# A change to a kernel

A Trainium2 kernel in raw Bass. Each change is traced through the code before it is run; then its result is given, and at the end why.

## The inputs

From the reference program:

~~~python
kernel_name = 'mk_flamingo_gated_d2_seqx_r4_3c956f'
~~~

The reference program's inputs, by name, type and shape:

~~~text
x: float32 [4, 512, 512]
ctx_1024: float32 [4, 512, 256]
g_xattn: float32 [2]
g_ffn: float32 [2]
L0_xattn_in_proj_w: float32 [512, 256]
L0_xattn_conv_w: float32 [512, 4]
L0_xattn_conv_b: float32 [512]
L0_xattn_x_proj_w: float32 [48, 512]
L0_xattn_dt_proj_w: float32 [512, 16]
L0_xattn_dt_proj_b: float32 [512]
L0_xattn_A_log: float32 [512, 16]
L0_xattn_D: float32 [512]
L0_ffn_gate_w: float32 [2048, 512]
L0_ffn_gate_b: float32 [2048]
L0_ffn_val_w: float32 [2048, 512]
L0_ffn_val_b: float32 [2048]
L0_ffn_out_w: float32 [512, 2048]
L0_ffn_out_b: float32 [512]
L1_xattn_Wq: float32 [512, 2048]
L1_xattn_Wk: float32 [256, 2048]
L1_xattn_Wv: float32 [256, 2048]
L1_xattn_Wo: float32 [2048, 512]
L1_xattn_gq: float32 [128]
L1_xattn_gk: float32 [128]
L1_ffn_gate_up_proj: float32 [4, 512, 1024]
L1_ffn_down_proj: float32 [4, 512, 512]
~~~

## The kernel

This version passes the check below. Parts that the changes do not touch are left out, as marked.

~~~python
import concourse.bass as bass
from concourse import mybir
from contextlib import ExitStack
F32 = mybir.dt.float32
BF16 = mybir.dt.bfloat16
ALU = mybir.AluOpType
ACT = mybir.ActivationFunctionType
AXX = mybir.AxisListType.X
VE = bass.BassVectorEngine
AE = bass.BassScalarEngine
TE = bass.BassTensorEngine
GE = bass.BassGpSimd
NB, L, DX, DC = 4, 512, 512, 256
NS, DR = 16, 16
HID = 2048
NH, HD = 16, 128
GH = 2
NG = NH // GH
GW = GH * HD
NE, IE = 4, 512
MAGIC = 12582912.0
EPS = 1e-5
NDMA = 140
UW = 18560
# ... lines 25 to 30 left out
        self.ap, self.free = ap, []
class Ring:
    def __init__(self, aps):
        self.slots, self.n = [Slot(a) for a in aps], 0
    def take(self):
        s = self.slots[self.n % len(self.slots)]
        self.n += 1
        free, s.free = s.free, []
        return s, free
class Program:
# ... lines 41 to 50 left out
    def pe(self, f, *args, deps=(), **kw):
        return self.put("pe", f, args, kw, deps)
    def dve(self, f, *args, deps=(), **kw):
        return self.put("dve", f, args, kw, deps)
    def act(self, f, *args, deps=(), **kw):
        return self.put("act", f, args, kw, deps)
    def pool(self, f, *args, deps=(), **kw):
        return self.put("pool", f, args, kw, deps)
    def dma(self, dst, src, deps=(), eng="sp"):
        n = len(self.dmas)
        deps = list(deps)
        if n >= NDMA:
            deps.append(self.dmas[n - NDMA])
        h = self.put(eng, "dma", (dst, src), {}, deps)
        h.sig = True
        h.sem, h.val = n % NDMA, 16 * (n // NDMA + 1)
        self.dmas.append(h)
        return h
    def last(self, *engs):
        return [self.q[e][-1][0] for e in engs if self.q[e]]
# ... lines 71 to 77 left out
    def emit(self, eng, e, esem, dsem):
        seen = {}
        for h, f, args, kw, deps in self.q[eng]:
            need = {}
            for d in deps:
                key = d.eng if d.sem is None else d.sem
# ... lines 84 to 94 left out
def flamingo(nc, A, out):
    ctx = ExitStack()
    with ctx:
        def sb(name, shape, dt=F32):
            return ctx.enter_context(nc.sbuf_tensor("s_" + name, shape, dt))
        P = Program()
# ... lines 101 to 115 stand in the diff
        xpw = sb("xpw", [128, 4, 48])
        dtw = sb("dtw", [16, DX])
        wqg = sb("wqg", [128, 4, HID], BF16)
        wqv = sb("wqv", [128, 4, HID], BF16)
# ... lines 120 to 126 stand in the diff
        dl = sb("dl", [128, 4, L])
        du = sb("du", [128, 4, L])
        M = sb("M", [128, 5120])
        xd = M[0:48, 4200:4712]
        bcs = [sb(f"bc{i}", [128, 2, L]) for i in range(2)]
        st = sb("st", [128, 64])
        U = sb("U", [128, UW])
        banks = [ctx.enter_context(nc.psum_tensor(f"p_{i}", [128, 512], F32)) for i in range(8)]
        ring = first = Ring(banks[4:8])
        Y = Ring(banks[0:4]).slots
# ... lines 137 to 144 left out
        h1 = pool(GE.memset, identf[:], 0.0)
        h1 = pool(GE.affine_select, out=identf[:], in_=identf[:], compare_op=ALU.not_equal, fill=1.0, base=0,
                  pattern=[[-1, 128]], channel_multiplier=1, deps=[h1])
        h_id = pool(GE.tensor_copy, identb[:], identf[:], deps=[h1])
        def load_batch(b, deps=()):
            hx = dma(xr[b % 2][:], A["x"][b].rearrange("(t p) d -> p t d", p=128), deps)
            hc = dma(cT[b % 2][:], A["ctxT"][b].rearrange("(t p) l -> p t l", p=128), deps)
            return hx, hc
        h_ip = dma(ipw[:], A["ipwT"].rearrange("(t p) e -> p t e", p=128))
        loaded = {0: load_batch(0)}
# ... lines 155 to 159 left out
        h_ob = dma(obt[:], A["out_b"].partition_broadcast(128))
# ... lines 161 to 163 left out
        h_ob = dve(VE.tensor_scalar, obt[:], obt[:], gts[:, 2:3], None, ALU.mult, deps=[h_ob, h_th])
        h_gqk = dve(VE.tensor_tensor, gqk[:, 0:1], gqk[:, 0:1], gqk[:, 1:2], ALU.mult, deps=[h_gq, h_gk])
        h_gqk = dve(VE.tensor_scalar, gqk[:, 0:1], gqk[:, 0:1], HD ** -0.5, None, ALU.mult, deps=[h_gqk])
        def rowstat(src, dst, h, tmp):
            a = dve(VE.bn_stats, tmp[:, 0:6], src, deps=h)
            a = dve(VE.bn_aggr, dst, tmp[:, 0:6], deps=[a])
            a = dve(VE.tensor_scalar, dst[:, 1:2], dst[:, 1:2], EPS, None, ALU.add, deps=[a])
            return pool(GE.tensor_tensor, dst[:, 1:2], dst[:, 1:2], mhalf[:, 0:1], ALU.pow, deps=[a, hm])
        def quantize():
# ... lines 173 to 178 stand in the diff
                v = A[name].rearrange("(t p) h -> p t h", p=128)
                hs = []
                for c in range(4):
                    dst = stg[(4 * w + c) % NST]
                    fr = loads[4 * w + c - NST][1] if 4 * w + c >= NST else []
# ... lines 184 to 188 left out
                    ha = act(AE.activation, junk, dst, ACT.Abs, accum_out=wab[:, 4 * w + c:4 * w + c + 1],
                             deps=[hl, ha])
                    hs.append(ha)
                    yield
                hr = dve(VE.tensor_reduce, wab[:, 12 + w:13 + w], wab[:, 4 * w:4 * w + 4], AXX, ALU.add, deps=hs)
                s, fr = ring.take()
                hp = pe(TE.matmul, s.ap[:, 0:1], onesf, wab[:, 12 + w:13 + w], start=True, stop=True,
                        deps=[h01, hr, *fr])
# ... lines 197 to 202 stand in the diff
                for c in range(4):
                    src = stg[(4 * w + c) % NST]
                    if w < 2:
                        dst = (wqg, wqv)[w][:, c, :]
                    else:
                        dst = wqo[:, 4 * c:4 * c + 4, :].rearrange("p t h -> p (t h)")
                    hb = dve(VE.tensor_scalar, dst, src, thr[:, 2 * w + 1:2 * w + 2], None, ALU.is_lt, deps=[ht])
                    hq = dve(VE.scalar_tensor_tensor, dst, src, thr[:, 2 * w:2 * w + 1], dst, ALU.is_gt,
                             ALU.subtract, deps=[hb])
# ... lines 212 to 217 stand in the diff
            hx, hc = loaded[b]
            x, c = xr[b % 2], cT[b % 2]
            xs = M[:, 0:2060].rearrange("p (t l) -> p t l", t=4)
# ... lines 221 to 227 stand in the diff
                s, fr = ring.take()
                for k in range(2):
                    hp = pe(TE.matmul, s.ap[:, :], ipw[:, k, t * 128:(t + 1) * 128], c[:, k, :], start=(k == 0),
                            stop=(k == 1), deps=[h_ip, hc, *fr])
                ha = act(AE.copy, xs[:, t, 3:515], s.ap[:, :], deps=[hp, *old])
# ... lines 233 to 281 left out
            for n in range(NS):
                bs, fr = bring.take()
                hb = [dma(bs.ap[:, i, :], bcd[b, i * NS + n].partition_broadcast(128), [hbc, *fr]) for i in range(2)]
                for g in range(2):
# ... lines 286 to 298 left out
                    h2 = dve(VE.tensor_tensor_scan, hs, a.ap, w.ap, 0.0, ALU.mult, ALU.add, deps=[h1, hmul, *he])
                    a.free.append(h2)
                    yield
                    hmul = dve(VE.tensor_tensor, wv, hs.rearrange("p (t l) -> p t l", t=2), rep(bs.ap[:, 1, :], 2),
                               ALU.mult, deps=[h2, hb[1]])
                    if b:
                        yv = u[:, 2 * g:2 * g + 2, :]
                        hy = dve(VE.tensor_tensor, yv, yv, wv, ALU.add, deps=[hmul, *hys])
                        hys = [*hys[-3:], hy]
                    else:
                        for t in range(2):
                            hy = pe(TE.matmul, Y[2 * g + t].ap[:, :], identf[:], wv[:, t, :], start=(n == 0),
                                    stop=(n == NS - 1), deps=[hmul, h_id])
# ... lines 312 to 318 stand in the diff
                hn = dve(VE.tensor_scalar, M1[:, t, :], x[:, t, :], st[:, 8 * t:8 * t + 1], st[:, 8 * t + 1:8 * t + 2],
                         ALU.subtract, ALU.mult, deps=[hst, *old])
                hzs.append(act(AE.activation, M1[:, t, :], M1[:, t, :], ACT.Silu, deps=[hn]))
            yield
# ... lines 323 to 335 left out
            for lt in range(4):
                s, fr = ring.take()
                for t in range(4):
                    hp = pe(TE.transpose, s.ap[:, t * 128:(t + 1) * 128], M0[:, t, lt * 128:(lt + 1) * 128], identf[:],
                            deps=[*hys, h_id, *fr])
                h1 = dve(VE.scalar_tensor_tensor, x[:, lt, :], s.ap[:, :], gts[:, 0:1], x[:, lt, :], ALU.mult, ALU.add,
# ... lines 342 to 348 stand in the diff
            (U[:, o:o + 1024], 4), (U[:, o + 1024:o + 1536], 2), (U[:, o + 1536:o + 2048], 2),
            (U[:, o + 2048:o + 3072], GH))) for o in (15488, 12288)])
        wv = {n: A[n].rearrange("(k p) n -> p k n", p=128) for n in ("Wq", "Wk", "Wv", "Wo")}
        pend = {}
        def fetch(b, g, deps):
            w, fr = wr.take()
            cs = slice(g * GW, (g + 1) * GW)
            deps = [*deps, *fr]
            hw = [dma(w.ap[1], wv["Wk"][:, :, cs], deps), dma(w.ap[2], wv["Wv"][:, :, cs], deps),
                  dma(w.ap[0], wv["Wq"][:, :, cs], deps), dma(w.ap[3], wv["Wo"][:, g * GH:(g + 1) * GH, :], deps)]
            pend[b, g] = (w, (hw[2], hw[0], hw[1], hw[3]))
        def quant(src, amax, dst, tmp, sc, dep, mul):
            a = dve(VE.tensor_scalar, sc[:, 0:1], amax, mul, EPS, ALU.mult, ALU.max, deps=dep)
            a = dve(VE.reciprocal, sc[:, 1:2], sc[:, 0:1], deps=[a])
            a = dve(VE.tensor_scalar, sc[:, 1:2], sc[:, 1:2], 127.0 * mul, None, ALU.mult, deps=[a])
# ... lines 364 to 432 stand in the diff
                    sv = s.ap[:, 0:256].bitcast(BF16)
                    for k in range(4):
                        hp = pe(TE.transpose, sv[:, k * 128:(k + 1) * 128],
                                hqs.ap[:, (4 * k4 + k) * 128:(4 * k4 + k + 1) * 128], identb[:], deps=[hq, *fr])
                    hc = act(AE.copy, ht_.ap[:, 4 * k4:4 * k4 + 4, :].rearrange("p k t -> p (k t)"), sv,
# ... lines 438 to 499 stand in the diff
            hn = dve(VE.tensor_scalar, tp.ap, x[:, t, :], q[:, 8 * t:8 * t + 1], q[:, 8 * t + 1:8 * t + 2],
                     ALU.subtract, ALU.mult, deps=[hst, *frt, *old])
            def turn():
                s, fr = ring.take()
                for k in range(4):
                    hp = pe(TE.transpose, s.ap[:, k * 128:(k + 1) * 128], tp.ap[:, k * 128:(k + 1) * 128], identf[:],
                            deps=[hn, h_id, *fr])
                tp.free.append(hp)
                hc = act(AE.copy, xT[:, :, t * 128:(t + 1) * 128],
                         s.ap[:, :].rearrange("p (k t) -> p k t", k=4), deps=[hp, *old])
                s.free.append(hc)
                return hc
            return turn
        nr = Ring([U[:, i * GW:(i + 1) * GW] for i in range(4)])
        sqr = Ring([U[:, 1024 + i * 512:1536 + i * 512] for i in range(GH)])
        kT = U[:, 2048:3072].rearrange("p (h t) -> p h t", h=GH)
        V = U[:, 3072:4096].rearrange("p (t n) -> p t n", t=4)
        axT = U[:, 4096:6144].rearrange("p (k t) -> p k t", k=4)
        OT = U[:, 6144:7168].rearrange("p (h t) -> p h t", h=GH)
        Pm = U[:, 7168:9216].rearrange("p (t n) -> p t n", t=4)
        PT = U[:, 9216:11264].rearrange("p (t n) -> p t n", t=4)
# ... lines 521 to 531 stand in the diff
                    for k in range(4):
                        hp = pe(TE.matmul, s.ap[:, :], w.ap[0][:, k, hd * 128:(hd + 1) * 128], axT[:, k, :],
                                start=(k == 0), stop=(k == 3), deps=[*S["hxT"], hw[0], *fr])
                    sq, frs = sqr.take()
                    h1 = act(AE.activation, sq.ap, s.ap[:, :], ACT.Square, deps=[hp, *frs, *S["old"]])
# ... lines 537 to 542 stand in the diff
                s, fr = ring.take()
                for hd in range(GH):
                    sq, h1 = S["sq"][hd]
                    for t in range(4):
                        hp = pe(TE.matmul, s.ap[:, 4 * hd + t:4 * hd + t + 1], sq.ap[:, t * 128:(t + 1) * 128],
                                ones[:], start=True, stop=True, deps=[h1, h0, *fr])
                    sq.free.append(hp)
                S["sq"] = []
                h1 = dve(VE.tensor_scalar, rq, s.ap[:, 0:4 * GH], 1.0 / HD, EPS, ALU.mult, ALU.add,
# ... lines 552 to 558 stand in the diff
                        hp = pe(TE.matmul, s.ap[:, 0:GW], c[:, k, t * 128:(t + 1) * 128], w.ap[1][:, k, :],
                                start=(k == 0), stop=(k == 1), deps=[hcx, hw[1], *fr])
                    nm, frn = nr.take()
                    h1 = act(AE.activation, nm.ap, s.ap[:, 0:GW], ACT.Square, deps=[hp, *frn, *S["old"]])
                    qs = aq[:, 32 + GH * t:32 + GH * t + GH]
                    h2 = dve(VE.tensor_reduce, qs, nm.ap.rearrange("p (h d) -> p h d", h=GH), AXX, ALU.add,
                             deps=[h1, *S["old"]])
                    h3 = dve(VE.tensor_scalar, qs, qs, 1.0 / HD, EPS, ALU.mult, ALU.add, deps=[h2])
                    h4 = pool(GE.tensor_tensor, qs, qs, mhalf[:, 0:GH], ALU.pow, deps=[h3, hm])
                    h5 = dve(VE.tensor_tensor, nm.ap.rearrange("p (h d) -> p h d", h=GH),
                             s.ap[:, 0:GW].rearrange("p (h d) -> p h d", h=GH),
                             qs.unsqueeze(2).to_broadcast([128, GH, HD]), ALU.mult, deps=[h4])
                    s.free.append(h5)
                    S["nk"].append((nm, h5))
                    if t % 2:
                        yield 1
            def turn_k():
# ... lines 576 to 583 stand in the diff
                             deps=[hp, h_gqk, *S["kq"], *S["old"]])
# ... lines 585 to 591 stand in the diff
                        hp = pe(TE.matmul, s.ap[:, 0:GW], c[:, k, t * 128:(t + 1) * 128], w.ap[2][:, k, :],
                                start=(k == 0), stop=(k == 1), deps=[hcx, hw[2], *fr])
                    hc = act(AE.copy, V[:, t, :], s.ap[:, 0:GW], deps=[hp, *S["pv"], *S["old"]])
                    s.free.append(hc)
                    S["hv"].append(hc)
                    if t % 2:
                        yield 1
            def scores(hd):
                mx, sm, rc = (aq[:, 64 + 16 * hd + 4 * i:68 + 16 * hd + 4 * i] for i in range(3))
                out_ = []
                for t in range(4):
# ... lines 603 to 609 left out
                    h2 = act(AE.activation, Pm[:, t, :], s.ap[:, :], ACT.Exp, bias=mx[:, t:t + 1], scale=rqt,
                             accum_out=sm[:, t:t + 1], deps=[h1, *S["pm"], *S["old"]])
                    s.free.append(h2)
                    h3 = dve(VE.reciprocal, rc[:, t:t + 1], sm[:, t:t + 1], deps=[h2])
# ... lines 614 to 617 left out
                S["rq"] = [h2]
                S["lasts"] = hp
            def turn_p():
                S["hpt"] = []
# ... lines 622 to 629 stand in the diff
                    if kt % 2:
                        yield 1
                S["pm"] = [hp]
            def mix(hd):
                s, fr = ring.take()
                for kt in range(4):
                    hp = pe(TE.matmul, s.ap[:, :], V[:, kt, hd * 128:(hd + 1) * 128], PT[:, kt, :],
                            start=(kt == 0), stop=(kt == 3), deps=[S["hpt"][kt], *S["hv"], *fr])
                S["pt"] = [hp]
                hc = act(AE.copy, OT[:, hd, :], s.ap[:, :], deps=[hp, *S["ot"], *S["old"]])
# ... lines 640 to 646 stand in the diff
                        hp = pe(TE.matmul, s.ap[:, :], OT[:, hd, t * 128:(t + 1) * 128], w.ap[3][:, hd, :],
                                start=(hd == 0), stop=(hd == GH - 1), deps=[*ho, hw[3], *fr])
                    h_x[b][t] = dve(VE.scalar_tensor_tensor, x[:, t, :], s.ap[:, :], gts[:, 1:2], x[:, t, :], ALU.mult,
                                    ALU.add, deps=[hp, h_x[b][t], h_th, *S["hxT"]])
                    s.free.append(h_x[b][t])
                    if t % 2:
# ... lines 653 to 707 stand in the diff
                S["pv"] = [mix(1)]
# ... lines 709 to 724 stand in the diff
                        wqo[:, 8 * i:8 * i + 8, :].bitcast(F32).rearrange("p k n -> p (k n)").rearrange(
                            "p (k n) -> p k n", k=4)) for i, w1 in enumerate((wqg, wqv))])
            old_w = P.last("pe")
            x3v = x3d.rearrange("(t j e) d -> e t j d", e=NE, j=128)
# ... lines 729 to 737 left out
            tmp = Ring([M[:, 1024 + i * 512:1536 + i * 512] for i in range(4)])
            state = {}
            def rows(e, bs):
                if e not in state:
                    state[e] = [*xq_.take(), *xTr.take(), [], []]
                    if e < 2:
                        state[e][1] = [*state[e][1], *h_x3[NB - 2 + e]]
                xs, fr, xt, frx, turns, hT = state[e]
                hx = fetch_x(e, xs, fr, bs)
                turns += [layer_T(xs.ap, hx[i], xt.ap, tmp, st, frx, b) for i, b in enumerate(bs)]
# ... lines 748 to 757 left out
        def moe(rows, turn, state, fetch_w, ws):
# ... lines 759 to 764 left out
            for e in range(NE):
# ... lines 766 to 790 left out
                for b in range(NB):
# ... lines 792 to 795 left out
                    h1 = dve(VE.scalar_tensor_tensor, x[:, b, :], s.ap[:, :], gts[:, 3:4], x[:, b, :], ALU.mult, ALU.add,
                             deps=[hp, *hT, h_th])
                    s.free.append(h1)
                    xs.free.append(dma(ov[e, :, b, :], x[:, b, :], [h1]))
                it_read = [hp]
# ... lines 801 to 832 stand in the diff
        block = ctx.enter_context(nc.Block())
        @block.tensor
        def _(e):
            P.emit("pe", e, esem, dsem)
        @block.vector
        def _(e):
            P.emit("dve", e, esem, dsem)
        @block.scalar
        def _(e):
            P.emit("act", e, esem, dsem)
        @block.gpsimd
        def _(e):
            P.emit("pool", e, esem, dsem)
        @block.sync
        def _(e):
            P.emit("sp", e, esem, dsem)
            for d in P.dmas[-NDMA:]:
                e.wait_ge(dsem[d.sem], d.val)
def kernel(**inputs):
    import numpy as np
    import concourse.bacc as bacc
# ... lines 854 to 862 stand in the diff
        "x": i["x"], "ctxT": i["ctx_1024"].transpose(0, 2, 1), "g_xattn": i["g_xattn"], "g_ffn": i["g_ffn"],
        "ipwT": i["L0_xattn_in_proj_w"].T,
        "xpwT": i["L0_xattn_x_proj_w"].T, "dtwT": i["L0_xattn_dt_proj_w"].T,
        "gateT": i["L0_ffn_gate_w"].T, "gate_b": i["L0_ffn_gate_b"], "valT": i["L0_ffn_val_w"].T,
# ... lines 867 to 880 left out
~~~

## The check

Each version is built for the chip and then run in the instruction-level simulator with its race detector on. The run must end, and the outputs must be finite and agree with the reference within bounds. A version can fail by a data race, a semaphore race, a deadlock, NaN or inf, wrong values, a read of memory that it has not written, or a refusal by the build. The simulator fills memory that was never written with NaN and refuses most reads of bytes that still belong to an earlier tile.

## Change 1, to the kernel above

~~~diff
--- before.py
+++ after.py
@@ -101,15 +101,17 @@
         pe, dve, act, pool, dma = P.pe, P.dve, P.act, P.pool, P.dma
         bcd = nc.dram_tensor("bc_scratch", [NB, 2 * NS, L], F32, kind="Internal").ap()
         x3d = nc.dram_tensor("x3_scratch", [NB * L, DX], F32, kind="Internal").ap()
+        brd = nc.dram_tensor("bias_scratch", [128, 1024], BF16, kind="Internal").ap()
         identf = sb("identf", [128, 128])
         identb = sb("identb", [128, 128], BF16)
         ones = sb("ones", [128, 1])
         fq = sb("fq", [128, 128])
         mhalf = sb("mhalf", [128, 16])
-        small = sb("small", [128, 94])
+        small = sb("small", [128, 97])
         Aneg = small[:, 0:64].rearrange("p (t n) -> p t n", t=4)
         cw = small[:, 64:80].rearrange("p (t k) -> p t k", t=4)
         cb, dtb, Dv, gqk = small[:, 80:84], small[:, 84:88], small[:, 88:92], small[:, 92:94]
+        pick = small[:, 94:97]
         gts = sb("gts", [128, 4])
         obt = sb("obt", [128, DX])
         ipw = sb("ipw", [128, 2, DX])
@@ -120,7 +122,7 @@
         wqo = sb("wqo", [128, 16, DX], BF16)
         wab = sb("wab", [128, 16])
         gam = sb("gam", [128, 3])
-        thr = sb("thr", [128, 6])
+        thr = sb("thr", [128, 8])
         xr = [sb(f"x{i}", [128, 4, DX]) for i in range(2)]
         cT = [sb(f"cT{i}", [128, 2, L]) for i in range(2)]
         u = sb("u", [128, 4, L])
@@ -173,6 +175,14 @@
             NST = 7
             stg = [U[:, i * 2048:(i + 1) * 2048] for i in range(NST)]
             junk = U[:, NST * 2048:(NST + 1) * 2048]
+            raw = U[:, 16512:17536]
+            rows, part = (U[:, o:o + 512].bitcast(BF16) for o in (17536, 18048))
+            hz = pool(GE.memset, raw, 0.0)
+            h_raw = []
+            for ch in range(4):
+                for i, name in enumerate(("gate_b", "val_b")):
+                    h_raw.append(dma(raw[32 * ch:32 * ch + 9, 512 * i:512 * i + 512],
+                                     A[name][512 * ch:512 * ch + 512].partition_broadcast(9), [hz]))
             ha = None
             loads, tot = [], []
             for w, name in enumerate(("gateT", "valT", "outT")):
@@ -197,6 +207,10 @@
                 hg = dve(VE.tensor_scalar, gam[:, w:w + 1], s.ap[:, 0:1], 1.0 / (DX * HID), EPS, ALU.mult, ALU.max,
                          deps=[hp])
                 s.free.append(hg)
+                if w < 2:
+                    hgs = dve(VE.reciprocal, thr[:, 6 + w:7 + w], gam[:, w:w + 1], deps=[hg])
+                    hbr = dve(VE.tensor_scalar, raw[:, 512 * w:512 * w + 512], raw[:, 512 * w:512 * w + 512],
+                              thr[:, 6 + w:7 + w], None, ALU.mult, deps=[hgs, *h_raw])
                 ht = dve(VE.tensor_scalar, thr[:, 2 * w:2 * w + 1], gam[:, w:w + 1], 0.5, None, ALU.mult, deps=[hg])
                 ht = dve(VE.tensor_scalar, thr[:, 2 * w + 1:2 * w + 2], gam[:, w:w + 1], -0.5, None, ALU.mult,
                          deps=[hg])
@@ -212,6 +226,19 @@
                     loads[4 * w + c][1].append(hq)
                     tot.append(hq)
                     yield
+                if w == 1:
+                    h1 = act(AE.copy, part, raw, deps=[hbr])
+                    yield
+                    h2 = dve(VE.tensor_scalar, rows, part, pick[:, 0:1], None, ALU.mult, deps=[h1, h_gq])
+                    h3 = dve(VE.tensor_tensor, raw, raw, part, ALU.subtract, deps=[h1])
+                    h1 = act(AE.copy, part, raw, deps=[h3, h2])
+                    yield
+                    h2 = dve(VE.scalar_tensor_tensor, rows, part, pick[:, 1:2], rows, ALU.mult, ALU.add,
+                             deps=[h1, h2])
+                    h3 = dve(VE.tensor_tensor, raw, raw, part, ALU.subtract, deps=[h1, h3])
+                    h2 = dve(VE.scalar_tensor_tensor, rows, raw, pick[:, 2:3], rows, ALU.mult, ALU.add,
+                             deps=[h2, h3])
+                    quantize.rows = dma(brd, rows, [h2])
             quantize.done = tot
         h_x = {}
         def mamba(b):
@@ -221,7 +248,7 @@
             ac = M[:, 2060:4108].rearrange("p (t l) -> p t l", t=4)
             M0 = M[:, 0:2048].rearrange("p (t l) -> p t l", t=4)
             M1 = M[:, 2048:4096].rearrange("p (t l) -> p t l", t=4)
-            old = P.last("dve", "act", "pe")
+            old = [fdone[b - 1]] if b else []
             hz = dve(VE.memset, xs[:, :, 0:3], 0.0, deps=old)
             hacc = []
             for t in range(4):
@@ -312,7 +339,7 @@
                     w.free.append(hy)
                     yield
                 bs.free += [hmul, h1]
-            old = P.last("dve", "act", "pe", "pool")
+            old = [hmul, hy]
             hzs = []
             for t in range(4):
                 hst = rowstat(x[:, t, :], st[:, 8 * t:8 * t + 2], [hx, *old], st[:, 8 * t + 2:8 * t + 8])
@@ -342,7 +369,10 @@
                          deps=[hp, h_th, *hzs])
                 s.free.append(h1)
                 h_x[b].append(h1)
-            yield
+                if lt % 2:
+                    yield
+            mdone[b] = h1
+        mdone, fdone = {}, {}
         bring = Ring([t[:] for t in bcs])
         fstate = {}
         wr = Ring([tuple(v.rearrange("p (k n) -> p k n", k=k) for v, k in (
@@ -364,69 +394,73 @@
             a = dve(VE.tensor_scalar, tmp, src, sc[:, 1:2], MAGIC, ALU.mult, ALU.add, deps=[a])
             return dve(VE.tensor_scalar, dst, tmp, MAGIC, 127.0, ALU.subtract, ALU.min,
                        deps=[a, *dep])
-        def ffn_in(b):
-            x = xr[b % 2]
-            xq, q = U[:, 1024:1536], fq
-            xqb = Ring([U[:, o:o + 256].bitcast(BF16) for o in (0, 1792)])
-            xT = [U[:, o:o + 256].bitcast(BF16).rearrange("p (k t) -> p k t", k=4) for o in (256, 512, 768, 1536)]
-            old = P.last("pe", "act")
-            hn_, hx_, sc_, hq_ = [], [], [], []
-            for t in range(4):
+        def flat(t):
+            return t[:, :, :].rearrange("p t l -> p (t l)")
+        fq_ring = Ring([M[:, o:o + 320].bitcast(BF16) for o in (3840, 4672)])
+        xTs = [M[:, 2048 + 320 * t:2368 + 320 * t].bitcast(BF16).rearrange("p (k t) -> p k t", k=5) for t in range(4)]
+        brow = M[:, 4160:4672].bitcast(BF16)
+        fxq = M[:, 3328:3840]
+        tr_ = Ring([M[:, 1024:1536], M[:, 1536:2048]])
+        hbr_ = Ring([flat(dl), flat(u)])
+        hqb_ = Ring([flat(du)[:, 0:1024].bitcast(BF16)])
+        hT_ = Ring([v.bitcast(BF16).rearrange("p (k t) -> p k t", k=16) for v in (flat(du)[:, 1024:2048], M[:, 0:1024])])
+        def ffn(b):
+            x, q = xr[b % 2], fq
+            old = [mdone[b]]
+            hrow = dma(brow, brd, [quantize.rows, *old])
+            hzz = [pool(GE.memset, s.ap[:, 512:640], 0.0, deps=old) for s in fq_ring.slots]
+            def enter(t):
                 xt = x[:, t, :]
                 qt = q[:, 32 * t:32 * t + 32]
                 hst = rowstat(xt, qt[:, 0:2], [h_x[b][t], *old], qt[:, 2:8])
-                hn = dve(VE.tensor_scalar, xq, xt, qt[:, 0:1], qt[:, 1:2], ALU.subtract, ALU.mult,
-                         deps=[hst, *hq_, *old])
-                ha = dve(VE.tensor_reduce, qt[:, 8:9], xq, AXX, ALU.max, apply_absolute_value=True, deps=[hn])
-                xb_, frb = xqb.take()
-                hq_ = [hq] = [quant(xq, qt[:, 8:9], xb_.ap, xq, qt[:, 10:12], [ha, *frb], 1.0)]
-                hs1 = dve(VE.tensor_scalar, qt[:, 12:13], qt[:, 10:11], gam[:, 0:1], 1.0 / 127.0, ALU.mult, ALU.mult,
-                          deps=[hq])
-                hs2 = dve(VE.tensor_scalar, qt[:, 13:14], qt[:, 10:11], gam[:, 1:2], 1.0 / 127.0, ALU.mult, ALU.mult,
-                          deps=[hq])
+                hn = dve(VE.tensor_scalar, fxq, xt, qt[:, 0:1], qt[:, 1:2], ALU.subtract, ALU.mult, deps=[hst, *old])
+                ho = pool(GE.tensor_tensor, xt, xt, obt[:], ALU.add, deps=[hn, h_ob])
+                yield
+                ha = dve(VE.tensor_reduce, qt[:, 8:9], fxq, AXX, ALU.max, apply_absolute_value=True, deps=[hn])
+                xb, frb = fq_ring.take()
+                hq = quant(fxq, qt[:, 8:9], xb.ap[:, 0:512], fxq, qt[:, 10:12], [ha, *frb], 1.0)
+                z = xb.ap[:, 512:640].rearrange("p (c r) -> p c r", c=4)
+                part, hp = qt[:, 11:12], hq
+                for i in range(3):
+                    hc = pool(GE.tensor_copy, z[:, :, 3 * i:3 * i + 3], part.unsqueeze(2).to_broadcast([128, 4, 3]),
+                              deps=[hp, *hzz, *frb])
+                    if i < 2:
+                        hp = pool(GE.tensor_tensor, qt[:, 22 + i:23 + i], part, z[:, 0, 3 * i:3 * i + 1], ALU.subtract,
+                                  deps=[hc])
+                        part = qt[:, 22 + i:23 + i]
+                h1 = dve(VE.tensor_scalar, qt[:, 12:13], qt[:, 10:11], gam[:, 0:1], 0.5 / 127.0, ALU.mult, ALU.mult,
+                         deps=[hq])
+                h2 = dve(VE.tensor_scalar, qt[:, 13:14], qt[:, 10:11], gam[:, 1:2], 2.0 / 127.0, ALU.mult, ALU.mult,
+                         deps=[hq])
+                h2 = dve(VE.tensor_tensor, qt[:, 13:14], qt[:, 13:14], qt[:, 12:13], ALU.mult, deps=[h1, h2])
+                yield
                 s, fr = ring.take()
-                sv = s.ap[:, 0:256].bitcast(BF16)
-                for k in range(4):
-                    hp = pe(TE.transpose, sv[:, k * 128:(k + 1) * 128], xb_.ap[:, k * 128:(k + 1) * 128], identb[:],
-                            deps=[hq, h_id, *fr])
-                xb_.free.append(hp)
-                hx_.append(act(AE.copy, xT[t].rearrange("p k t -> p (k t)"), sv, deps=[hp, *old]))
-                s.free.append(hx_[-1])
-                hn_.append(hn)
-                sc_.append((hs1, hs2))
+                sv = s.ap[:, 0:320].bitcast(BF16)
+                for k in range(5):
+                    hp = pe(TE.transpose, sv[:, k * 128:(k + 1) * 128], xb.ap[:, k * 128:(k + 1) * 128], identb[:],
+                            deps=[hq, hc, h_id, *fr])
+                xb.free.append(hp)
+                hx = act(AE.copy, xTs[t].rearrange("p k t -> p (k t)"), sv, deps=[hp, *old])
+                s.free.append(hx)
+                ready.append((hx, h1, h2, ho))
                 yield
-            fstate[b] = (hn_, hx_, sc_)
-        def ffn(b):
-            x, q = xr[b % 2], fq
-            xT = [U[:, o:o + 256].bitcast(BF16).rearrange("p (k t) -> p k t", k=4) for o in (256, 512, 768, 1536)]
-            gb, vb = U[:, 2048:4096], U[:, 13312:15360]
-            g1r, tr, v1r = (Ring([U[:, o + i:o + i + 512] for i in (0, 512)]) for o in (4096, 5120, 6144))
-            hbr = Ring([U[:, o:o + 2048] for o in (7168, 9216)])
-            hqb = Ring([U[:, 11264:12288].bitcast(BF16)])
-            hT = Ring([U[:, 12288:13312].bitcast(BF16).rearrange("p (k t) -> p k t", k=16)])
-            hn_, hx_, sc_ = fstate.pop(b)
-            old = P.last("dve", "act", "pe", "pool")
-            h_gb, h_vb = [], []
-            for ch in range(4):
-                cs = slice(ch * 512, (ch + 1) * 512)
-                h_gb.append(dma(gb[:, cs], A["gate_b"][cs].partition_broadcast(128), old))
-                h_vb.append(dma(vb[:, cs], A["val_b"][cs].partition_broadcast(128), old))
-            fetch(b, 0, P.last("pe"))
             def quant_hidden(t, hslot, hhs):
                 qt = q[:, 32 * t:32 * t + 32]
                 h = hslot.ap
                 ha = dve(VE.tensor_reduce, qt[:, 16:17], h, AXX, ALU.max, apply_absolute_value=True, deps=hhs)
-                hqs, frq = hqb.take()
+                hqs, frq = hqb_.take()
                 hq = quant(h, qt[:, 16:17], hqs.ap, h, qt[:, 18:20], [ha, *frq], 0.5)
                 hslot.free.append(hq)
                 hs3 = dve(VE.tensor_scalar, qt[:, 20:21], qt[:, 18:19], gam[:, 2:3], 1.0 / 127.0, ALU.mult, ALU.mult,
                           deps=[hq])
                 hs3 = dve(VE.tensor_scalar, qt[:, 20:21], qt[:, 20:21], gts[:, 2:3], None, ALU.mult, deps=[hs3, h_th])
-                return t, hqs, hq, hs3
-            def finish(t, hqs, hq, hs3):
+                return hqs, hq, hs3
+            def leave(t, hslot, hhs):
                 xt = x[:, t, :]
                 qt = q[:, 32 * t:32 * t + 32]
-                ht_, frt = hT.take()
+                hqs, hq, hs3 = quant_hidden(t, hslot, hhs)
+                yield
+                ht_, frt = hT_.take()
                 hev = []
                 for k4 in range(4):
                     s, fr = ring.take()
@@ -438,62 +472,73 @@
                              deps=[hp, *frt, *old])
                     s.free.append(hc)
                     hev.append(hc)
+                    if k4 % 2:
+                        yield
                 hqs.free.append(hp)
-                yield
                 s, fr = ring.take()
                 for k in range(16):
                     hp = pe(TE.matmul, s.ap[:, :], ht_.ap[:, k, :], wqo[:, k, :], start=(k == 0), stop=(k == 15),
                             deps=[*hev, *fr])
                 ht_.free.append(hp)
-                h1 = dve(VE.scalar_tensor_tensor, xt, s.ap[:, :], qt[:, 20:21], xt, ALU.mult, ALU.add,
-                         deps=[hp, hs3, hn_[t]])
-                s.free.append(h1)
-                h_x[b][t] = dve(VE.tensor_tensor, xt, xt, obt[:], ALU.add, deps=[h1, h_ob])
-            ready = None
-            for t in range(4):
+                yield
+                h_x[b][t] = fdone[b] = dve(VE.scalar_tensor_tensor, xt, s.ap[:, :], qt[:, 20:21], xt, ALU.mult, ALU.add,
+                                           deps=[hp, hs3, ready[t][3]])
+                s.free.append(h_x[b][t])
+            def middle(t):
                 qt = q[:, 32 * t:32 * t + 32]
-                hslot, frh = hbr.take()
+                hx, hs1, hs2, _ = ready[t]
+                hslot, frh = hbr_.take()
                 h = hslot.ap
                 hhs = []
-                tail = finish(*ready) if ready else iter(())
+                def product(ch, w, o):
+                    cs = slice(ch * 512, (ch + 1) * 512)
+                    s, fr = ring.take()
+                    for k in range(4):
+                        pe(TE.matmul, s.ap[:, :], xTs[t][:, k, :], w[:, k, cs], start=(k == 0), stop=False,
+                           deps=[hx, *quantize.done, *fr])
+                    r = slice(32 * ch, 32 * ch + 9)
+                    return s, pe(TE.matmul, s.ap[:, :], xTs[t][r, 4, :], brow[r, o:o + 512], start=False, stop=True,
+                                 deps=[hrow])
                 for ch in range(4):
-                    cs = slice(ch * 512, (ch + 1) * 512)
-                    s, fr = ring.take()
-                    for k in range(4):
-                        hp = pe(TE.matmul, s.ap[:, :], xT[t][:, k, :], wqg[:, k, cs], start=(k == 0), stop=(k == 3),
-                                deps=[hx_[t], *quantize.done, *fr])
-                    g1, frg = g1r.take()
-                    h1 = dve(VE.scalar_tensor_tensor, g1.ap, s.ap[:, :], qt[:, 12:13], gb[:, cs], ALU.mult, ALU.add,
-                             deps=[hp, sc_[t][0], h_gb[ch], *frg, *old])
-                    s.free.append(h1)
-                    tt, frt = tr.take()
-                    h2 = act(AE.activation, tt.ap, g1.ap, ACT.Tanh, scale=0.5, deps=[h1, *frt])
-                    yield
-                    s, fr = ring.take()
-                    for k in range(4):
-                        hp = pe(TE.matmul, s.ap[:, :], xT[t][:, k, :], wqv[:, k, cs], start=(k == 0), stop=(k == 3),
-                                deps=[hx_[t], *fr])
-                    v1, frv = v1r.take()
-                    h4 = dve(VE.scalar_tensor_tensor, v1.ap, s.ap[:, :], qt[:, 13:14], vb[:, cs], ALU.mult, ALU.add,
-                             deps=[hp, sc_[t][1], h_vb[ch], *frv, *old])
-                    s.free.append(h4)
-                    h3 = dve(VE.scalar_tensor_tensor, tt.ap, tt.ap, 1.0, g1.ap, ALU.add, ALU.mult, deps=[h2])
-                    g1.free.append(h3)
-                    h5 = pool(GE.tensor_tensor, h[:, cs], tt.ap, v1.ap, ALU.mult, deps=[h3, h4, *frh, *old])
+                    s, hp = product(ch, wqg, 0)
+                    tt, frt = tr_.take()
+                    h2 = act(AE.activation, tt.ap, s.ap[:, :], ACT.Tanh, scale=qt[:, 12:13],
+                             deps=[hp, hs1, *frt, *old])
+                    yield
+                    s2, hp2 = product(ch, wqv, 512)
+                    h3 = dve(VE.scalar_tensor_tensor, tt.ap, tt.ap, 1.0, s.ap[:, :], ALU.add, ALU.mult, deps=[h2, hp])
+                    s.free.append(h3)
+                    yield
+                    h5 = dve(VE.scalar_tensor_tensor, h[:, ch * 512:(ch + 1) * 512], s2.ap[:, :], qt[:, 13:14], tt.ap,
+                             ALU.mult, ALU.mult, deps=[hp2, h3, hs2, *frh, *old])
+                    s2.free.append(h5)
                     tt.free.append(h5)
-                    v1.free.append(h5)
                     hhs.append(h5)
-                    if ch:
-                        next(tail, None)
-                    yield
-                ready = quant_hidden(t, hslot, hhs)
-            yield from attn_head(b)
-            tail = finish(*ready)
-            next(tail)
-            yield
-            attn_turn(b)
-            next(tail, None)
-            yield
+                return hslot, hhs
+            ready = []
+            yield from enter(0)
+            last = None
+            for t in range(4):
+                nxt = enter(t + 1) if t < 3 else iter(())
+                mid = middle(t)
+                n = 0
+                while True:
+                    try:
+                        next(mid)
+                    except StopIteration as done:
+                        hid = done.value
+                        break
+                    yield
+                    n += 1
+                    if n in (2, 4, 6):
+                        next(nxt, None)
+                    if last and n % 2:
+                        next(last, None)
+                for other in (nxt, last or iter(())):
+                    for _ in other:
+                        yield
+                last = leave(t, *hid)
+            yield from last
         def layer_T(x, hx, xT, tmp, q, old, t):
             hst = rowstat(x[:, t, :], q[:, 8 * t:8 * t + 2], [hx, *old], q[:, 8 * t + 2:8 * t + 8])
             tp, frt = tmp.take()
@@ -521,11 +566,11 @@
         qT = U[:, 11264:12288].rearrange("p (h t) -> p h t", h=GH)
         aq = U[:, 15360:15488]
         rq = aq[:, 48:48 + 4 * GH]
-        astate = {}
-        def attn_parts(b):
-            x, c, hcx = xr[b % 2], cT[b % 2], loaded[b][1]
-            S = {"kq": [], "hq": [], "hk": [], "hv": [], "sq": [], "nk": [], "rq": [], "pm": [], "pt": [], "pv": [],
+        def attn_parts():
+            S = {"axr": [], "kq": [], "hq": [], "hk": [], "hv": [], "sq": [], "nk": [], "rq": [], "pm": [], "pt": [], "pv": [],
                  "ot": [], "ho": [], "hrq": None, "old": [], "hxT": []}
+            def rows(b, tiles):
+                return [layer_T(xr[b % 2], h_x[b][t], axT, sqr, aq, [*S["axr"], *S["old"]], t) for t in tiles]
             def proj_q(w, hw):
                 for hd in range(GH):
                     s, fr = ring.take()
@@ -537,6 +582,7 @@
                     hc = act(AE.copy, qT[:, hd, :], s.ap[:, :], deps=[hp, *S["kq"], *S["old"]])
                     s.free += [h1, hc]
                     S["hq"].append(hc)
+                    S["axr"] = [hp]
                     S["sq"].append((sq, h1))
                     yield 1
             def norm_q():
@@ -552,7 +598,8 @@
                          deps=[hp, *S["rq"], *S["old"]])
                 s.free.append(h1)
                 S["hrq"] = pool(GE.tensor_tensor, rq, rq, mhalf[:, 0:4 * GH], ALU.pow, deps=[h1, hm])
-            def proj_k(w, hw):
+            def proj_k(b, w, hw):
+                c, hcx = cT[b % 2], loaded[b][1]
                 for t in range(4):
                     s, fr = ring.take()
                     for k in range(2):
@@ -576,8 +623,7 @@
                 for t, (nm, h5) in enumerate(S["nk"]):
                     s, fr = ring.take()
                     for hd in range(GH):
-                        hp = pe(TE.transpose, s.ap[:, hd * 128:(hd + 1) * 128], nm.ap[:, hd * 128:(hd + 1) * 128],
-                                identf[:], deps=[h5, h_id, *fr])
+                        hp = pe(TE.transpose, s.ap[:, hd * 128:(hd + 1) * 128], nm.ap[:, hd * 128:(hd + 1) * 128], identf[:], deps=[h5, h_id, *fr])
                     nm.free.append(hp)
                     hc = act(AE.activation, kT[:, :, t * 128:(t + 1) * 128],
                              s.ap[:, 0:GW].rearrange("p (h t) -> p h t", h=GH), ACT.Copy, scale=gqk[:, 0:1],
@@ -585,7 +631,8 @@
                     s.free.append(hc)
                     S["hk"].append(hc)
                 S["nk"] = []
-            def proj_v(w, hw):
+            def proj_v(b, w, hw):
+                c, hcx = cT[b % 2], loaded[b][1]
                 for t in range(4):
                     s, fr = ring.take()
                     for k in range(2):
@@ -622,8 +669,7 @@
                 for kt in range(4):
                     s, fr = ring.take()
                     for t in range(4):
-                        hp = pe(TE.transpose, s.ap[:, t * 128:(t + 1) * 128], Pm[:, t, kt * 128:(kt + 1) * 128],
-                                identf[:], deps=[*S["hpn"], *fr])
+                        hp = pe(TE.transpose, s.ap[:, t * 128:(t + 1) * 128], Pm[:, t, kt * 128:(kt + 1) * 128], identf[:], deps=[*S["hpn"], *fr])
                     hc = act(AE.copy, PT[:, kt, :], s.ap[:, :], deps=[hp, *S["pt"], *S["old"]])
                     s.free.append(hc)
                     S["hpt"].append(hc)
@@ -640,7 +686,8 @@
                 s.free.append(hc)
                 S["ho"].append(hc)
                 return hp
-            def project(w, hw, ho):
+            def project(b, w, hw, ho):
+                x = xr[b % 2]
                 for t in range(4):
                     s, fr = ring.take()
                     for hd in range(GH):
@@ -653,55 +700,55 @@
                         yield 1
                 S["ot"] = [hp]
                 w.free.append(hp)
-            return S, proj_q, norm_q, proj_k, turn_k, proj_v, scores, turn_p, mix, project
-        def attn_head(b):
-            parts = attn_parts(b)
-            S, proj_q, norm_q, proj_k, turn_k, proj_v, *_ = parts
-            S["old"] = old = P.last("pe", "dve", "pool")
-            tmp = Ring([Pm[:, i, :] for i in range(4)])
-            w, hw = pend.pop((b, 0))
-            turns = [layer_T(xr[b % 2], h_x[b][t], axT, tmp, aq, old, t) for t in range(2)]
-            yield from proj_k(w, hw)
-            yield from proj_v(w, hw)
-            astate[b] = (parts, w, hw, turns, tmp, old)
-        def attn_turn(b):
-            parts, w, hw, turns, tmp, old = astate[b]
-            S = parts[0]
-            turns.append(layer_T(xr[b % 2], h_x[b][2], axT, tmp, aq, old, 2))
-            for f in turns:
-                S["hxT"].append(f())
-            parts[4]()
-        def attn(b):
-            parts, w, hw, turns, tmp, old = astate.pop(b)
-            S, proj_q, norm_q, proj_k, turn_k, proj_v, scores, turn_p, mix, project = parts
-            fetch(b, 1, P.last("pe", "dve"))
-            f = layer_T(xr[b % 2], h_x[b][3], axT, tmp, aq, old, 3)
+            return S, rows, proj_q, norm_q, proj_k, turn_k, proj_v, scores, turn_p, mix, project
+        def attn():
+            S, rows, proj_q, norm_q, proj_k, turn_k, proj_v, scores, turn_p, mix, project = attn_parts()
             S["old"] = P.last("dve", "act", "pe", "pool")
-            yield
-            S["hxT"].append(f())
+            groups = [(b, g) for b in range(NB) for g in range(NG)]
+            fetch(0, 0, S["old"])
+            fetch(0, 1, S["old"])
+            w, hw = pend.pop((0, 0))
+            yield from proj_k(0, w, hw)
+            yield from proj_v(0, w, hw)
+            turn_k()
+            yield None
+            for i in range(2):
+                S["hxT"] += [f() for f in rows(0, (2 * i, 2 * i + 1))]
             yield from proj_q(w, hw)
             norm_q()
-            yield
             late = None
-            for g in range(NG):
+            begin(1)
+            for n, (b, g) in enumerate(groups):
+                nxt = groups[n + 1] if n + 1 < len(groups) else None
                 yield from scores(0)
                 if late:
                     yield from project(*late)
-                    if g + 1 < NG:
-                        fetch(b, g + 1, [])
+                    if g == 0:
+                        h_x3[b - 1] = [dma(x3d[(b - 1) * L + t * 128:(b - 1) * L + (t + 1) * 128, :],
+                                           xr[(b - 1) % 2][:, t, :], [h_x[b - 1][t]]) for t in range(4)]
+                        begin(b + 1)
+                    if nxt:
+                        fetch(*nxt, [])
                 yield from turn_p()
                 mix(0)
                 yield from scores(1)
-                here = (w, hw)
-                if g + 1 < NG:
+                here = (b, w, hw)
+                if nxt:
                     S["kq"] = [S["lasts"]]
                     S["hq"], S["hk"] = [], []
-                    w, hw = pend.pop((b, g + 1))
-                    yield from proj_k(w, hw)
+                    w, hw = pend.pop(nxt)
+                    if nxt[0] != b:
+                        yield None
+                        turns = rows(nxt[0], (0, 1))
+                    yield from proj_k(nxt[0], w, hw)
+                    if nxt[0] != b:
+                        S["hxT"] = [f() for f in turns]
+                        yield 1
+                        turns = rows(nxt[0], (2, 3))
+                        yield 1
+                        S["hxT"] += [f() for f in turns]
+                        yield 1
                     yield from proj_q(w, hw)
-                elif b + 1 < NB:
-                    yield None
-                    yield from ffn_in(b + 1)
                 else:
                     yield from tail[0][3]()
                 yield from turn_p()
@@ -709,16 +756,15 @@
                 late = (*here, S["ho"])
                 S["ho"] = []
                 yield 1
-                if g + 1 < NG:
+                if nxt:
                     norm_q()
                     S["hv"] = []
-                    yield from proj_v(w, hw)
+                    yield from proj_v(nxt[0], w, hw)
                     turn_k()
                     yield 1
             yield from project(*late)
-            h_x3[b] = [dma(x3d[b * L + t * 128:b * L + (t + 1) * 128, :], x_t(b)[:, t, :], [h_x[b][t]]) for t in range(4)]
-        def x_t(b):
-            return xr[b % 2]
+            h_x3[b] = [dma(x3d[b * L + t * 128:b * L + (t + 1) * 128, :], xr[b % 2][:, t, :], [h_x[b][t]])
+                       for t in range(4)]
         h_x3 = {}
         def moe_setup():
             wr = Ring([(w1[:, :, :].bitcast(F32).rearrange("p k n -> p (k n)").rearrange("p (k n) -> p k n", k=4),
@@ -801,32 +847,37 @@
                 w.free.append(hp)
                 if e + 2 < NE:
                     ws[e + 2] = fetch_w(e + 2)
-        def weave(main, side, rate):
+        side = []
+        def begin(b):
+            if b < NB:
+                loaded[b] = load_batch(b, [*h_x3[b - 2], *P.last("pe")] if b > 1 else [])
+                side.append(layer0(b))
+            else:
+                f = moe_setup()
+                tail.append((*f[:5], {0: f[0](0), 1: f[0](1)}))
+        def layer0(b):
+            yield from mamba(b)
+            yield from ffn(b)
+        def weave(main, rate):
             credit = 0.0
             for step in main:
-                credit = 1e9 if step is None else credit + rate * (step or 0)
-                while credit >= 1 and next(side, 0) != 0:
+                credit = 1e9 if step is None else credit + rate * step
+                while side and credit >= 1:
+                    if next(side[0], 0) == 0:
+                        side.pop(0)
                     credit -= 1
-            for _ in side:
+                if not side:
+                    credit = 0.0
+        tail = []
+        side.append(quantize())
+        weave((1 for _ in mamba(0)), 0.5)
+        for s in side:
+            for _ in s:
                 pass
-        def layers(b):
-            for _ in ffn(b):
-                yield 0.3
-            if b == NB - 1:
-                f = moe_setup()
-                tail.append((f[0], f[1], f[2], f[3], f[4], {0: f[0](0), 1: f[0](1)}))
-            for step in attn(b):
-                yield step
-        tail = []
-        weave((1 for _ in mamba(0)), quantize(), 0.5)
+        side[:] = [ffn(0)]
         ring = Ring([])
         ring.slots = Y + first.slots
-        for _ in ffn_in(0):
-            pass
-        for b in range(NB):
-            if b + 1 < NB:
-                loaded[b + 1] = load_batch(b + 1, h_x3[b - 1] + P.last("pe") if b else [])
-            weave(layers(b), mamba(b + 1) if b + 1 < NB else iter(()), 0.55)
+        weave(attn(), 0.95)
         fetch_w, rows, turn, _, state, ws = tail[0]
         moe(rows, turn, state, fetch_w, ws)
         P.number()
@@ -854,9 +905,11 @@
     from concourse.bass_utils import run_bass_kernel_spmd as run
     i = {k: np.asarray(v) for k, v in inputs.items()}
     cols = lambda a: np.asarray(a).reshape(4, 128, -1).transpose(1, 0, 2).reshape(128, -1)
+    r = np.arange(128) % 32
+    pick = np.stack([(r < 9) & (r % 3 == j) for j in range(3)], axis=1).astype(np.float32)
     small = np.concatenate([
         cols(i["L0_xattn_A_log"]), cols(i["L0_xattn_conv_w"]), cols(i["L0_xattn_conv_b"]),
-        cols(i["L0_xattn_dt_proj_b"]), cols(i["L0_xattn_D"]), i["L1_xattn_gq"][:, None], i["L1_xattn_gk"][:, None],
+        cols(i["L0_xattn_dt_proj_b"]), cols(i["L0_xattn_D"]), i["L1_xattn_gq"][:, None], i["L1_xattn_gk"][:, None], pick,
     ], axis=1)
     host = {
         "small": small,
~~~

### Trace

1. Hunks in order.
 - Scratch `brd` in DRAM; `small` widened to 97 with `pick`; `thr` widened to 8.
 - `quantize`: `raw` U[16512:17536], `rows` U[17536:18048], `part` U[18048:18560], eight bias DMAs, scaling, a three-way bf16 split, DMA `rows` to `brd`.
 - `mamba`: `old` narrowed twice; `mdone` and `fdone` added.
 - `ffn`: moved from U to M, dl, du, u; bias now enters through a K=9 matmul.
 - `attn`: one generator over 32 groups, with `rows(b, tiles)`, `axr` and a shared `sqr`.
 - `weave`, `begin`, `side` rewritten; host adds `pick`.

2. Widths. Small holds 64+16+4+4+4+1+1+3 = 97 columns, matching `small[:, 94:97]`. SBUF growth is 3+2 floats per partition, so no sum is needed. In U, staging ends at 7*2048 = 14336 and junk at 16384. Raw starts at 16512 and part ends at 18560 = UW. No overlap inside quantize.

3. Bias arithmetic. Are unused rows of `raw` defined? The memset `hz` covers all 128 partitions, and the DMAs wait for it. Scaling waits for `*h_raw`. Rows 32ch+3i+j hold bias part j through `pick`, and z columns 3i..3i+2 hold part i of 127/amax. The nine products sum to bias/gamma * 127/amax. `qt[:,12]` = amax*gamma0*0.5/127 turns the gate PSUM into g/2 for Tanh. `qt[:,13]` becomes the product of both full scales, so h = (1+tanh)*g*v as before. Values close.

4. Matmul legality. For ch=3, both operands start at partition 96 with 9 rows, `xTs[t][96:105, 4, :]` and `brow[96:105, ...]`, matching start partitions on a 32-row boundary. The four K=128 matmuls use start only at k=0 and the fifth stops the group. The Skill's TensorE page keeps matmuls in program order. Its PSUM page warns about different row tiles into one bank concurrently; here a full-array matmul precedes a row-tile one sharing that row group. The output is 512 fp32, one bank.

5. FFN memory. M: hT 0:1024, tr 1024:2048, xTs 2048:3328, fxq 3328:3840, padded quant slots 3840:4160 and 4672:4992, brow 4160:4672. All are disjoint and below 5120. du splits into hqb 0:1024 and hT 1024:2048. Could z pads be NaN? `hzz` zeroes 512:640 in both slots, and `hc` waits for it. The transpose writes 640 bf16 = 1280 bytes, within a bank.

6. Narrowed orders. Does `old = [fdone[b - 1]]` cover all of ffn(b-1)? The last tile's update waits for wqo matmuls, which follow hT copies, hqb, h, tanh, both products and hrow; each PE predecessor precedes it in order. `old=[hmul, hy]` covers the final scan product and, for b=0, the last identity matmul into Y. `mdone[b]` is the last residual update, following the M0 transposes and the silu steps. Closed.

7. Weave, first trips. `quantize` is drained before side=[ffn(0)]. `attn` fetches (0,0) and (0,1), emits proj_k and proj_v, and `yield None` drains ffn(0) before `rows(0, ...)`. `begin(1)` puts layer0(1) in side. At (0,7) the None makes sure that it is drained before `rows(1, ...)`. At group (1,0), the late project is batch 0's, h_x3[0] is set, and begin(2) uses h_x3[0]. At (3,0), begin(4) calls `moe_setup` after ffn(3) drained; `f[0]` is fetch_w by the final unpacking, so h_x3[3] is not looked up there. No missing key or cycle appears.

8. Attention rings. `rows` takes both `sqr` slots; their frees arrive at `f()`, before the next pair or proj_q takes them. The previous proj_q slots were freed by norm_q. axT overwrite waits for `S["axr"]`, the last proj_q matmul. Weight slots: fetch of group n+1 follows the project of n-1, whose hp is in `w.free`. Closed.

9. Hand-over of U from quantize to attention. The new reader of rows is a DMA: `quantize.rows = dma(brd, rows, [h2])`, source U[17536:18048]. Its handle is waited for only in `hrow = dma(brow, brd, [quantize.rows, *old])`. The previous code had no such reader. In the new order `attn` runs first: `S["old"] = P.last("dve", "act", "pe", "pool")` then `fetch(0, 0, S["old"])`. ffn(0) has not started, so hrow is not yet queued.
   The first slot of `wr` is o=15488; `w.ap[3]` is U[o+2048:o+3072] = U[17536:18560], filled by the Wo DMA. It overwrites exactly the 512 columns of `rows`, plus `part`.

10. Is that write ordered after the read by another route? `S["old"]` names four compute engines and leaves out sp. No printed compute instruction waits for `quantize.rows`; the outT pass waits for its own loads and thresholds. Fresh-slot `fr` is empty. Semaphore reuse orders DMA n after n-140, but about 12 weight loads, 8 bias loads, mamba's 32 broadcasts and setup loads stay well below 140, so the Wo load does not meet it. Both DMAs are on sp, but the Trainium skill's DMA page ("Two DMAs through the same engine are not ordered") says nothing orders DMAs across the 16 engines and that only the completion semaphore orders them. The wait code left out in `emit` acts on listed deps, and this one is not listed.
    In time, the read likely finished during the outT pass, so values would be right; by happens-before the pair is unordered.

11. Other U hand-overs: `raw` and `part` are touched last by DVE/ACT, all inside `S["old"]`. Loads into stg are followed by `hq` on DVE. Only the brd store has no listed wait. Reuse of x and cT names h_x3 DMAs explicitly, as does the MoE code with `xs.free.append(dma(...))`; this store lacks the same care.

12. Weighing. Arithmetic, shapes and the generator schedule hold. The one open pair is the DMA read of U[17536:18048] into `brd` against the Wo weight load of group (0,0), with no wait on the store's handle between. If it is an ordering gap, it is one on every schedule, though not necessarily damage. The forecast is a data race report; the doubt is whether the detector treats one sp queue, or long separation, as order.

Verdict before the run: it fails with a data race (chance of passing: 36 in 100).

### Result

The version passed the check.

## Why change 1 passed

A near version failed with a data race:

~~~text
RaceCondition: Single-core race (core 0)
WRITE(s_U) without proper synchronization with prior op READ(s_U) which is PE instruction #432, but this WRITE is only synchronized with PE instructions through #431.
Prior Instruction I-578 :  PE Matmult wait:S[e_dve]>=301 out=[dt.float32@p_4_set:[[512, 128], [1, 128]]] in=[dt.float32@s_identf_set:[[128, 128], [1, 128]], dt.float32@s_U_set+1024:[[18560, 128], [1, 128]]] start_tensor_calc=True stop_tensor_calc=True is_transpose=True tile_size=(128, 128) tile_position=(0, 0) 
[cut]
~~~

From that version to this one:

~~~diff
--- before.py
+++ after.py
@@ -570,6 +570,6 @@
             S = {"axr": [], "kq": [], "hq": [], "hk": [], "hv": [], "sq": [], "nk": [], "rq": [], "pm": [], "pt": [], "pv": [],
                  "ot": [], "ho": [], "hrq": None, "old": [], "hxT": []}
-            def rows(b):
-                return [layer_T(xr[b % 2], h_x[b][t], axT, sqr, aq, [*S["axr"], *S["old"]], t) for t in range(4)]
+            def rows(b, tiles):
+                return [layer_T(xr[b % 2], h_x[b][t], axT, sqr, aq, [*S["axr"], *S["old"]], t) for t in tiles]
             def proj_q(w, hw):
                 for hd in range(GH):
@@ -713,7 +713,6 @@
             turn_k()
             yield None
-            turns = rows(0)
-            for f in turns:
-                S["hxT"].append(f())
+            for i in range(2):
+                S["hxT"] += [f() for f in rows(0, (2 * i, 2 * i + 1))]
             yield from proj_q(w, hw)
             norm_q()
@@ -741,8 +740,12 @@
                     if nxt[0] != b:
                         yield None
-                        turns = rows(nxt[0])
+                        turns = rows(nxt[0], (0, 1))
                     yield from proj_k(nxt[0], w, hw)
                     if nxt[0] != b:
                         S["hxT"] = [f() for f in turns]
+                        yield 1
+                        turns = rows(nxt[0], (2, 3))
+                        yield 1
+                        S["hxT"] += [f() for f in turns]
                         yield 1
                     yield from proj_q(w, hw)
~~~

The easiest place to break is the two-slot ring `sqr = Ring([U[:, 1024 + i * 512:1536 + i * 512] for i in range(GH)])`. `layer_T` takes a slot and writes it at once, but only `turn()` runs `tp.free.append(hp)`. By the code, no more than two tiles may be taken before their turns. `for i in range(2): S["hxT"] += [f() for f in rows(0, (2 * i, 2 * i + 1))]` keeps to that, as do the pairs (0, 1) and (2, 3) at later batches.

The near version took four at once, so the third take found an empty free list. Its message shows a PE transpose reading `s_U_set+1024`, slot 0's first column, and a write synchronized only through #431. Likely this is tile 0's first transpose against tile 2's normalised write. The ring count agrees: 56 takes by `ffn(0)` plus 12 by keys and values make 68, and 68 mod 8 gives `p_4`.

The `rows` store and the Wo load still overlap at U[17536:18048], with no printed dependency. The detector reported nothing; likely it orders a later DMA's write after an earlier DMA's read within one ring, or an unprinted line orders the pair. On a chip that order holds only within one ring, and nothing is ordered across the engines over which a DMA's packets may be spread.

The trace in hindsight. Steps 9 and 10 decided the forecast. The overlap is real: `rows` begins at 17536 and the first `w.ap[3]` also begins there. What was assumed is that the detector reports the pair because "only the completion semaphore orders them". That is stricter than the chip's rule, since within one ring a later write also comes after an earlier read; whether the checker applies it to two DMAs on `sp` was left as a doubt, then outweighed. No printed code settles this, so the run disagrees with the forecast without proving the pair ordered. Step 10's reason to expect correct values, that the store likely finished early, is a timing guess, not run.

Step 8 visited the risk that the near version shows and closed it correctly: frees "arrive at `f()`, before the next pair". It did not count the takes or quote the pairing line, and step 12 named no rank for it.

To carry over. When generators defer the consumer that frees a ring slot, count takes against slots before each deferred call. For two same-queue DMAs over the same bytes, judge the chip's order by the completion semaphore, except that within one ring a later write comes after an earlier read, and forecast the checker's report separately.
